# A change to a kernel

A Trainium2 kernel in raw Bass. Each change is traced through the code before it is run; then its result is given, and at the end why.

## The inputs

From the reference program:

~~~python
kernel_name = 'mk_conv_preact_d1_conv_nhwc128_34a615'
_drawn_inputs = setup_inputs
def setup_inputs(seed: int = 0):
    np.random.seed(seed)
    _w = jnp.asarray
    def _rec_inputs():
        import jax
        import jax.numpy as jnp
        _gk = jax.random.key(seed)
        x = -1.904e-05 + 0.9999 * jax.random.normal(jax.random.fold_in(_gk, 1), (8, 200, 288, 128), jnp.float32)
        return x
    x = _rec_inputs()
    def _L0_conv_setup():
        import jax, jax.numpy as jnp
        import numpy as np
        B, N, L, D, K = (8, 200, 288, 128, 128)
        key = jax.random.key(seed)
        ks = jax.random.split(key, 6)
        s = 1.0 / np.sqrt(D)
        return {'X': jax.random.normal(ks[0], (B, N, L, D), dtype=jnp.float32), 'pattern': jax.random.normal(ks[1], (K, D), dtype=jnp.float32), 'Wq': jax.random.normal(ks[2], (D, D), dtype=jnp.float32) * s, 'bq': jax.random.normal(ks[3], (D,), dtype=jnp.float32) * s, 'Wk': jax.random.normal(ks[4], (D, D), dtype=jnp.float32) * s, 'bk': jax.random.normal(ks[5], (D,), dtype=jnp.float32) * s}
    _L0_conv_all = _L0_conv_setup()
    _L0_conv_in = {k: v for k, v in _L0_conv_all.items() if k in ('pattern', 'Wq', 'bq', 'Wk', 'bk', )}
    del _L0_conv_all
    return {
        "x": x,
        "L0_conv_pattern": _L0_conv_in["pattern"],
        "L0_conv_Wq": _L0_conv_in["Wq"],
        "L0_conv_bq": _L0_conv_in["bq"],
        "L0_conv_Wk": _L0_conv_in["Wk"],
        "L0_conv_bk": _L0_conv_in["bk"],
    }
def setup_inputs(seed=0):
    import zlib
    import numpy as np
    out = dict(_drawn_inputs(seed))
    spreads = {}
    factors = {'L0_conv_bq': 4.64, 'L0_conv_bk': 8.0}
    for name, (base, spread) in spreads.items():
        noise = np.random.default_rng([zlib.crc32(name.encode()), seed]).standard_normal(out[name].shape)
        drawn = base * np.exp(spread * noise) if base else spread * noise
        out[name] = jnp.asarray(drawn.astype(out[name].dtype))
    for name, factor in factors.items():
        out[name] = (out[name] * factor).astype(out[name].dtype)
    return out
~~~

## The kernel

This version passes the check below.

~~~python
from contextlib import ExitStack
import concourse.bass as bass
from concourse import mybir
ALU = mybir.AluOpType
ACT = mybir.ActivationFunctionType
F32 = mybir.dt.float32
AX_X = mybir.AxisListType.X
P = 128
TILES = 3
GROUP_CHUNK = 3
CHUNK_T = TILES * GROUP_CHUNK
SLAB_CHUNKS = 5
SLABS = 10
SLAB_BUFS = 6
PAIRS = SLABS // 2
HELD_FROM = 7
CHUNKS = SLABS * SLAB_CHUNKS
HELD = (SLABS - HELD_FROM) * SLAB_CHUNKS
AGAIN = CHUNKS - HELD
XBUFS = 5
STEPS = CHUNKS * GROUP_CHUNK
NG = 32
EPS = 1e-5
RING = 3
BANKS = 2
LOWEST = -3.0e38
TURN_LAG = 3
MIX_LAG = 4
RECIP_LAG = 3
STATS_STEPS = 134
SUM_AT, MEAN_AT, SQUARES_AT, MOMENTS_AT, SCALE_AT = 137, 139, 142, 144, 147
POOL_VARIANCES_AT, POOL_SQUARES_AT, POOL_RSTD_AT = 133, 136, 141
NORM_PE, NORM_DVE, NORM_POOL = 3, 9, 4
def program(nc, x, pattern, Wq, bq, Wk, bk, out):
    B, H, W_, C = x.shape
    K = pattern.shape[0]
    assert C == P and K == P
    tokens = H * W_
    assert tokens == P * CHUNKS * CHUNK_T
    assert AGAIN % XBUFS == 0 and SLABS + SLAB_BUFS >= HELD_FROM + SLABS - HELD_FROM
    CW = C // NG
    W1 = C + 1
    inv_sqrt_d = float(C) ** -0.5
    half_count = 2 * SLAB_CHUNKS * CHUNK_T * CW // 2
    means = PAIRS * 2
    G = B * STEPS
    SPARE = TILES * K
    x_chunks = x.rearrange("b h w c -> (b h w c)").rearrange("(n p f) -> n p f", p=P, f=CHUNK_T * C)
    out_chunks = out.rearrange("b h w c -> (b h w c)").rearrange("(n p f) -> n p f", p=P, f=CHUNK_T * C)
    with ExitStack() as ctx:
        def sb(name, shape, dt=F32):
            return ctx.enter_context(nc.sbuf_tensor(name, shape, dt))
        def sem(name):
            return ctx.enter_context(nc.semaphore(name))
        slab = sb("slab", [P, SLAB_BUFS, SLAB_CHUNKS, CHUNK_T * C])
        x_sb = sb("x_sb", [P, XBUFS, CHUNK_T * C])
        xT_sb = sb("xT_sb", [P, RING, TILES * P])
        shift_sb = sb("shift_sb", [P, RING, TILES * K])
        top = sb("top", [P, RING, TILES])
        prob_sb = sb("prob_sb", [P, RING, TILES * P])
        y_sb = sb("y_sb", [P, RING, TILES * C])
        rsum = sb("rsum", [P, RING, TILES])
        ident = sb("ident", [P, P])
        mean_w = sb("mean_w", [P, P])
        pat_aug = sb("pat_aug", [P, W1])
        Wq_sb = sb("Wq_sb", [P, C])
        Wk_sb = sb("Wk_sb", [P, C])
        bq_sb = sb("bq_sb", [P, 1])
        bk_sb = sb("bk_sb", [P, 1])
        WkT_sb = sb("WkT_sb", [P, P])
        patT_sb = sb("patT_sb", [P, P])
        patkT_sb = sb("patkT_sb", [P, K])
        A_sb = sb("A_sb", [P, K])
        bias_c = sb("bias_c", [P, K])
        M_sb = sb("M_sb", [P, 2, K])
        bias_sb = sb("bias_sb", [P, K])
        stats = sb("stats", [P, NG, PAIRS, 6])
        mean_sum = sb("mean_sum", [P, NG])
        dev = sb("dev", [P, NG, means])
        dev2 = sb("dev2", [P, NG, means])
        spread = sb("spread", [P, NG, means])
        spread_sum = sb("spread_sum", [P, NG])
        by_channel = sb("by_channel", [P, 2, NG, CW])
        neg_mean = sb("neg_mean", [P, 1])
        var_eps = sb("var_eps", [P, 1])
        minus_half = sb("minus_half", [P, 1])
        part_weight = sb("part_weight", [P, NG])
        rstd = sb("rstd", [P, 1])
        def banks(name):
            return ctx.enter_context(nc.psum_tensor(name, [P, BANKS, 512], F32))
        xT_ps = banks("xT_ps")
        logit_ps = banks("logit_ps")
        turn_ps = banks("turn_ps")
        mix_ps = banks("mix_ps")
        x_turned = sem("x_turned")
        x_cols = sem("x_cols")
        logits_ready = sem("logits_ready")
        maxed = sem("maxed")
        shifted = sem("shifted")
        logits_turned = sem("logits_turned")
        probs = sem("probs")
        mixed = sem("mixed")
        recips = sem("recips")
        scaled = sem("scaled")
        added = sem("added")
        x_loaded = [sem(f"x_loaded{i}") for i in range(XBUFS)]
        out_stored = [sem(f"out_stored{i}") for i in range(2)]
        slab_loaded = [sem(f"slab_loaded{i}") for i in range(SLAB_BUFS)]
        pair_used = sem("pair_used")
        consts_loaded = sem("consts_loaded")
        pool_const = sem("pool_const")
        vec_const = sem("vec_const")
        set_pe = sem("set_pe")
        set_dve = sem("set_dve")
        norm_pe = sem("norm_pe")
        norm_dve = sem("norm_dve")
        norm_pool = sem("norm_pool")
        block = ctx.enter_context(nc.Block())
        def wait_group(eng, done, g):
            if g >= 0:
                eng.wait_ge(done, g + 1)
        def input_chunk(a):
            return AGAIN + a if a < HELD else a - HELD
        def chunk_place(b, a):
            if a < HELD:
                return slab[:, (SLABS * b + HELD_FROM + a // SLAB_CHUNKS) % SLAB_BUFS, a % SLAB_CHUNKS, :]
            return x_sb[:, (a - HELD) % XBUFS, :]
        def group_columns(g):
            b, k = divmod(g, STEPS)
            cols = slice(k % GROUP_CHUNK * TILES * C, (k % GROUP_CHUNK + 1) * TILES * C)
            return chunk_place(b, k // GROUP_CHUNK)[:, cols]
        def tile(ap, buf, t, width=P, step=P):
            return ap[:, buf, t * step:t * step + width]
        @block.sync
        def _(sp):
            def load_piece(b, j, i):
                buf = (SLABS * b + j) % SLAB_BUFS
                sp.dma_start(slab[:, buf, i, :],
                             x_chunks[b * CHUNKS + j * SLAB_CHUNKS + i]).then_inc(slab_loaded[buf], 16)
            def wait_pair(b, p):
                sp.wait_ge(pair_used, b * PAIRS + p + 1)
            def load_again(b, i):
                sp.dma_start(x_sb[:, i % XBUFS, :], x_chunks[b * CHUNKS + i]).then_inc(x_loaded[i % XBUFS], 16)
            def wait_stored(w):
                sp.wait_ge(out_stored[w % 2], (w // 2 + 1) * 16)
            for j in range(SLABS):
                if j >= SLAB_BUFS and j % 2 == 0:
                    wait_pair(0, (j - SLAB_BUFS) // 2)
                for i in range(SLAB_CHUNKS):
                    load_piece(0, j, i)
            for i in range(XBUFS):
                load_again(0, i)
            for j in range(3):
                if j != 1:
                    wait_pair(0, (j + SLABS - SLAB_BUFS) // 2)
                for i in range(SLAB_CHUNKS):
                    load_piece(1, j, i)
            def refill(w):
                b, a = divmod(w, CHUNKS)
                if a < HELD:
                    if b + 1 < B:
                        load_piece(b + 1, 3 + a // SLAB_CHUNKS, a % SLAB_CHUNKS)
                else:
                    nxt = a - HELD + XBUFS
                    if nxt < AGAIN:
                        load_again(b, nxt)
                    elif b + 1 < B:
                        load_again(b + 1, nxt - AGAIN)
            def load_ahead(b, a):
                at = a - 2 * SLAB_CHUNKS
                if at < 0 or at >= 7 * SLAB_CHUNKS:
                    return
                j, i = 6 + at // SLAB_CHUNKS, at % SLAB_CHUNKS
                to = b + 1 + j // SLABS
                if to >= B:
                    return
                if i == 0:
                    wait_pair(b + 1, (j - SLAB_BUFS) // 2)
                load_piece(to, j % SLABS, i)
            for w in range(B * CHUNKS):
                b, a = divmod(w, CHUNKS)
                wait_group(sp, added, w * GROUP_CHUNK + GROUP_CHUNK - 1)
                sp.dma_start(out_chunks[b * CHUNKS + input_chunk(a)],
                             chunk_place(b, a)).then_inc(out_stored[w % 2], 16)
                wait_stored(w)
                refill(w)
                load_ahead(b, a)
        @block.gpsimd
        def _(pool):
            pool.memset(part_weight[:, :], 1.0 / half_count).then_inc(pool_const, 1)
            pool.memset(ident[:, :], 0.0).then_inc(pool_const, 1)
            pool.memset(mean_w[:, :], 1.0 / (P * means)).then_inc(pool_const, 1)
            pool.memset(minus_half[:, :], -0.5).then_inc(pool_const, 1)
            pool.wait_ge(pool_const, 4)
            pool.affine_select(out=ident[:, :], in_=ident[:, :], compare_op=ALU.not_equal, fill=1.0,
                               base=0, pattern=[[-1, P]], channel_multiplier=1).then_inc(pool_const, 1)
            def own_variances(b):
                pool.wait_ge(norm_dve, b * NORM_DVE + 1)
                own = stats[:, :, :, :].rearrange("p g s (h f) -> p g (s h) f", f=3)[:, :, :, 2]
                weight = part_weight[:, :].unsqueeze(2).broadcast_to((P, NG, means))
                pool.tensor_tensor(spread[:, :, :], own, weight, ALU.mult).then_inc(norm_pool, 1)
            def squares(b):
                pool.wait_ge(norm_dve, b * NORM_DVE + 3)
                pool.tensor_tensor(dev2[:, :, :], dev[:, :, :], dev[:, :, :], ALU.mult).then_inc(norm_pool, 1)
                pool.wait_ge(norm_pool, b * NORM_POOL + 2)
                pool.tensor_tensor(spread[:, :, :], spread[:, :, :], dev2[:, :, :], ALU.add).then_inc(norm_pool, 1)
            def inverse_std(b):
                pool.wait_ge(norm_dve, b * NORM_DVE + 7)
                pool.tensor_tensor(rstd[:, :], var_eps[:, :], minus_half[:, :], ALU.pow).then_inc(norm_pool, 1)
            own_variances(0)
            squares(0)
            inverse_std(0)
            for g in range(G):
                b, k = divmod(g, STEPS)
                if b + 1 < B:
                    if k == POOL_VARIANCES_AT:
                        own_variances(b + 1)
                    if k == POOL_SQUARES_AT:
                        squares(b + 1)
                    if k == POOL_RSTD_AT:
                        inverse_std(b + 1)
                wait_group(pool, scaled, g)
                pool.tensor_tensor(group_columns(g), group_columns(g), y_sb[:, g % RING, :],
                                   ALU.add).then_inc(added, 1)
        @block.scalar
        def _(act):
            for dst, src in ((Wk_sb[:, :], Wk), (pat_aug[:, 0:C], pattern), (Wq_sb[:, :], Wq),
                             (bq_sb[:, :], bq.rearrange("(p a) -> p a", a=1)),
                             (bk_sb[:, :], bk.rearrange("(p a) -> p a", a=1))):
                act.dma_start(dst, src).then_inc(consts_loaded, 16)
            def evacuate_x(g):
                wait_group(act, logits_ready, g - RING)
                act.wait_ge(x_turned, g + 1)
                act.activation(xT_sb[:, g % RING, :], xT_ps[:, g % BANKS, 0:TILES * P],
                               ACT.Copy).then_inc(x_cols, 1)
            def scale(g):
                wait_group(act, added, g - RING)
                act.wait_ge(recips, g + 1)
                for t in range(TILES):
                    last = act.activation(tile(y_sb, g % RING, t), tile(mix_ps, g % BANKS, t, C, W1),
                                          ACT.Copy, scale=rsum[:, g % RING, t:t + 1])
                last.then_inc(scaled, 1)
            def exponential(g):
                wait_group(act, mixed, g - RING)
                act.wait_ge(logits_turned, g + 1)
                act.activation(prob_sb[:, g % RING, :], turn_ps[:, g % BANKS, 0:TILES * P],
                               ACT.Exp).then_inc(probs, 1)
            for s in range(G + MIX_LAG + 1):
                if s < G:
                    evacuate_x(s)
                if 0 <= s - MIX_LAG - 1 < G:
                    scale(s - MIX_LAG - 1)
                if 0 <= s - TURN_LAG < G:
                    exponential(s - TURN_LAG)
        @block.vector
        def _(dve):
            dve.memset(pat_aug[:, C:W1], 1.0).then_inc(vec_const, 1)
            dve.wait_ge(set_pe, 1)
            dve.tensor_copy(WkT_sb[:, :], xT_ps[:, 0, 0:P]).then_inc(set_dve, 1)
            dve.tensor_copy(patT_sb[:, :], xT_ps[:, 0, P:2 * P]).then_inc(set_dve, 1)
            dve.wait_ge(set_pe, 2)
            dve.tensor_scalar(patkT_sb[:, :], logit_ps[:, 0, 0:K], bk_sb[:, 0:1], None, ALU.add).then_inc(set_dve, 1)
            dve.wait_ge(set_pe, 3)
            dve.tensor_scalar(A_sb[:, :], turn_ps[:, 0, 0:K], inv_sqrt_d, None, ALU.mult).then_inc(set_dve, 1)
            dve.tensor_scalar(bias_c[:, :], turn_ps[:, 0, K:2 * K], inv_sqrt_d, None, ALU.mult).then_inc(set_dve, 1)
            def pair_stats(b, p, group):
                first = (SLABS * b + 2 * p) % SLAB_BUFS
                if group == 0:
                    for j in (2 * p, 2 * p + 1):
                        turn = (SLABS * b + j) // SLAB_BUFS + 1
                        dve.wait_ge(slab_loaded[(SLABS * b + j) % SLAB_BUFS], 16 * SLAB_CHUNKS * turn)
                view = slab[:, first:first + 2].rearrange("p s i (t g e) -> p (s i t) g e", g=NG, e=CW)
                done = dve.bn_stats(stats[:, group, p, :], view[:, :, group, :])
                if group == NG - 1:
                    done.then_inc(pair_used, 1)
            part = stats[:, :, :, :].rearrange("p g s (h f) -> p g (s h) f", f=3)
            def link(b, step, ins):
                ins.then_inc(norm_dve, 1)
                dve.wait_ge(norm_dve, b * NORM_DVE + step)
            def by_channels(b, step, i, s):
                link(b, step, dve.tensor_copy(by_channel[:, i], s[:, :].unsqueeze(2).broadcast_to((P, NG, CW))))
            def sum_of_means(b):
                dve.wait_ge(pair_used, (b + 1) * PAIRS)
                link(b, 1, dve.tensor_reduce(mean_sum[:, :], part[:, :, :, 1], AX_X, ALU.add))
                by_channels(b, 2, 0, mean_sum)
            def deviations(b):
                dve.wait_ge(norm_pe, b * NORM_PE + 1)
                mean = logit_ps[:, MEAN_AT % BANKS, SPARE:SPARE + NG].unsqueeze(2).broadcast_to((P, NG, means))
                link(b, 3, dve.tensor_tensor(dev[:, :, :], part[:, :, :, 1], mean, ALU.subtract))
            def sum_of_squares(b):
                dve.wait_ge(norm_pool, b * NORM_POOL + 3)
                link(b, 4, dve.tensor_reduce(spread_sum[:, :], spread[:, :, :], AX_X, ALU.add))
                by_channels(b, 5, 1, spread_sum)
            def moments(b):
                dve.wait_ge(norm_pe, b * NORM_PE + 2)
                got = logit_ps[:, MOMENTS_AT % BANKS, SPARE:SPARE + 2]
                link(b, 6, dve.tensor_scalar(neg_mean[:, :], got[:, 0:1], -1.0, None, ALU.mult))
                link(b, 7, dve.tensor_scalar(var_eps[:, :], got[:, 1:2], EPS, None, ALU.add))
            def scale_rows(b):
                dve.wait_ge(norm_pool, (b + 1) * NORM_POOL)
                link(b, 8, dve.tensor_scalar(M_sb[:, b % 2, :], A_sb[:, :], rstd[:, 0:1], None, ALU.mult))
            def bias(b):
                dve.wait_ge(norm_pe, b * NORM_PE + 3)
                link(b, 9, dve.tensor_tensor(bias_sb[:, :], logit_ps[:, 0, SPARE:SPARE + K], bias_c[:, :], ALU.add))
            def largest(g):
                for t in range(TILES):
                    own = tile(logit_ps, g % BANKS, t)
                    last = dve.tensor_tensor_reduce(own, own, bias_sb[:, :], 1.0, LOWEST, ALU.add, ALU.max,
                                                    top[:, g % RING, t:t + 1])
                last.then_inc(maxed, 1)
            def shift(g):
                wait_group(dve, logits_turned, g - RING)
                dve.wait_ge(maxed, g + 1)
                dve.tensor_tensor(shift_sb[:, g % RING, :].rearrange("p (t k) -> p t k", t=TILES),
                                  logit_ps[:, g % BANKS, 0:TILES * K].rearrange("p (t k) -> p t k", t=TILES),
                                  top[:, g % RING, :].unsqueeze(2).broadcast_to((P, TILES, K)),
                                  ALU.subtract).then_inc(shifted, 1)
            def reciprocal(g):
                wait_group(dve, scaled, g - RING)
                dve.wait_ge(mixed, g + 1)
                sums = mix_ps[:, g % BANKS, 0:TILES * W1].rearrange("p (t c) -> p t c", t=TILES)[:, :, C]
                dve.reciprocal(rsum[:, g % RING, :], sums).then_inc(recips, 1)
            def stats_due(b, k):
                if b + 1 >= B or k >= STATS_STEPS:
                    return []
                lo, hi = (PAIRS * NG * i // STATS_STEPS for i in (k, k + 1))
                return [divmod(i, NG) for i in range(lo, hi)]
            for p in range(PAIRS):
                for group in range(NG):
                    pair_stats(0, p, group)
            sum_of_means(0)
            deviations(0)
            sum_of_squares(0)
            moments(0)
            scale_rows(0)
            bias(0)
            for g in range(G):
                b, k = divmod(g, STEPS)
                due = stats_due(b, k)
                dve.wait_ge(logits_ready, g + 1)
                if k == 0 and b > 0:
                    bias(b)
                if k == MOMENTS_AT and b + 1 < B:
                    moments(b + 1)
                largest(g)
                for p, group in due[:1]:
                    pair_stats(b + 1, p, group)
                shift(g)
                if g >= RECIP_LAG:
                    reciprocal(g - RECIP_LAG)
                for p, group in due[1:]:
                    pair_stats(b + 1, p, group)
                if b + 1 < B:
                    if k == SUM_AT:
                        sum_of_means(b + 1)
                    if k == MEAN_AT:
                        deviations(b + 1)
                    if k == SQUARES_AT:
                        sum_of_squares(b + 1)
                    if k == SCALE_AT:
                        scale_rows(b + 1)
            for g in range(G - RECIP_LAG, G):
                reciprocal(g)
        @block.tensor
        def _(pe):
            pe.wait_ge(consts_loaded, 16 * 5)
            pe.wait_ge(pool_const, 5)
            pe.wait_ge(vec_const, 1)
            pe.transpose(xT_ps[:, 0, 0:P], Wk_sb[:, :], ident[:, :])
            pe.transpose(xT_ps[:, 0, P:2 * P], pat_aug[:, 0:C], ident[:, :]).then_inc(set_pe, 1)
            pe.wait_ge(set_dve, 2)
            pe.matmul(logit_ps[:, 0, 0:K], WkT_sb[:, :], patT_sb[:, :], start=True, stop=True).then_inc(set_pe, 1)
            pe.wait_ge(set_dve, 3)
            pe.matmul(turn_ps[:, 0, 0:K], Wq_sb[:, :], patkT_sb[:, :], start=True, stop=True)
            pe.matmul(turn_ps[:, 0, K:2 * K], bq_sb[:, :].broadcast_to((P, P)), patkT_sb[:, :],
                      start=True, stop=True).then_inc(set_pe, 1)
            pe.wait_ge(set_dve, 5)
            def mean_product(b):
                pe.wait_ge(norm_dve, b * NORM_DVE + 1)
                pe.matmul(logit_ps[:, MEAN_AT % BANKS, SPARE:SPARE + NG], mean_w[:, :], mean_sum[:, :],
                          start=True, stop=True).then_inc(norm_pe, 1)
            def moment_products(b):
                pe.wait_ge(norm_dve, b * NORM_DVE + 5)
                for i in range(2):
                    last = pe.matmul(logit_ps[:, MOMENTS_AT % BANKS, SPARE + i:SPARE + i + 1],
                                     by_channel[:, i].rearrange("p g e -> p (g e)"),
                                     mean_w[:, 0:1], start=True, stop=True)
                last.then_inc(norm_pe, 1)
            def bias_product(b):
                pe.wait_ge(norm_dve, b * NORM_DVE + 8)
                pe.matmul(logit_ps[:, 0, SPARE:SPARE + K], neg_mean[:, :].broadcast_to((P, P)),
                          M_sb[:, b % 2, :], start=True, stop=True).then_inc(norm_pe, 1)
            def turn_x(g):
                b, k = divmod(g, STEPS)
                a = k // GROUP_CHUNK
                if a >= HELD and k % GROUP_CHUNK == 0:
                    i = a - HELD
                    pe.wait_ge(x_loaded[i % XBUFS], (b * (AGAIN // XBUFS) + i // XBUFS + 1) * 16)
                wait_group(pe, x_cols, g - BANKS)
                x_now = group_columns(g)
                for t in range(TILES):
                    last = pe.transpose(tile(xT_ps, g % BANKS, t), x_now[:, t * C:(t + 1) * C], ident[:, :])
                last.then_inc(x_turned, 1)
            def logits(g):
                b, k = divmod(g, STEPS)
                wait_group(pe, shifted, g - BANKS)
                if b + 1 < B:
                    if k == MEAN_AT:
                        mean_product(b + 1)
                    if k == MEAN_AT + BANKS:
                        pe.wait_ge(norm_dve, (b + 1) * NORM_DVE + 3)
                    if k == MOMENTS_AT:
                        moment_products(b + 1)
                if k == 0 and b > 0:
                    bias_product(b)
                pe.wait_ge(x_cols, g + 1)
                for t in range(TILES):
                    last = pe.matmul(tile(logit_ps, g % BANKS, t), tile(xT_sb, g % RING, t), M_sb[:, b % 2, :],
                                     start=True, stop=True)
                last.then_inc(logits_ready, 1)
            def turn_logits(g):
                wait_group(pe, probs, g - BANKS)
                pe.wait_ge(shifted, g + 1)
                for t in range(TILES):
                    last = pe.transpose(tile(turn_ps, g % BANKS, t), tile(shift_sb, g % RING, t), ident[:, :])
                last.then_inc(logits_turned, 1)
            def mix(g):
                wait_group(pe, scaled, g - BANKS)
                pe.wait_ge(probs, g + 1)
                for t in range(TILES):
                    last = pe.matmul(tile(mix_ps, g % BANKS, t, W1, W1), tile(prob_sb, g % RING, t), pat_aug[:, :],
                                     start=True, stop=True)
                last.then_inc(mixed, 1)
            mean_product(0)
            moment_products(0)
            bias_product(0)
            pe.wait_ge(norm_dve, NORM_DVE)
            for s in range(G + MIX_LAG):
                if s < G:
                    turn_x(s)
                if 0 <= s - 1 < G:
                    logits(s - 1)
                if 0 <= s - TURN_LAG < G:
                    turn_logits(s - TURN_LAG)
                if 0 <= s - MIX_LAG < G:
                    mix(s - MIX_LAG)
_INS = ['x', 'L0_conv_pattern', 'L0_conv_Wq', 'L0_conv_bq', 'L0_conv_Wk', 'L0_conv_bk']
_OUTS = [((8, 200, 288, 128), 'float32')]
def kernel(**inputs):
    import numpy as _np
    import concourse.bacc as _bacc
    from concourse import mybir as _mybir
    from concourse.bass_utils import run_bass_kernel_spmd as _run
    nc = _bacc.Bacc("TRN2", target_bir_lowering=False, num_devices=1)
    arrays, args = {}, []
    for name in _INS:
        a = _np.ascontiguousarray(inputs[name])
        arrays[f"in_{name}_dram"] = a
        args.append(nc.dram_tensor(f"in_{name}_dram", a.shape, _mybir.dt.from_np(a.dtype), kind="ExternalInput").ap())
    for i, (shape, dtype) in enumerate(_OUTS):
        dt = _mybir.dt.from_np(_np.dtype(dtype))
        args.append(nc.dram_tensor(f"out_{i}_dram", shape, dt, kind="ExternalOutput").ap())
    program(nc, *args)
    r = _run(nc, [arrays], core_ids=[0])
    got = tuple(r.results[0][f"out_{i}_dram"] for i in range(len(_OUTS)))
    return got[0]
~~~

## The check

Each version is built for the chip and then run in the instruction-level simulator with its race detector on. The run must end, and the outputs must be finite and agree with the reference within bounds. A version can fail by a data race, a semaphore race, a deadlock, NaN or inf, wrong values, a read of memory that it has not written, or a refusal by the build. The simulator fills memory that was never written with NaN and refuses most reads of bytes that still belong to an earlier tile.

## Change 1, to the kernel above

~~~diff
--- before.py
+++ after.py
@@ -27,6 +27,8 @@
 TURN_LAG = 3
 MIX_LAG = 4
 RECIP_LAG = 3
+STORE_LAG = 7
+STORES = HELD + XBUFS
 STATS_STEPS = 134
 SUM_AT, MEAN_AT, SQUARES_AT, MOMENTS_AT, SCALE_AT = 137, 139, 142, 144, 147
 POOL_VARIANCES_AT, POOL_SQUARES_AT, POOL_RSTD_AT = 133, 136, 141
@@ -104,7 +106,7 @@
         scaled = sem("scaled")
         added = sem("added")
         x_loaded = [sem(f"x_loaded{i}") for i in range(XBUFS)]
-        out_stored = [sem(f"out_stored{i}") for i in range(2)]
+        out_stored = [sem(f"out_stored{i}") for i in range(STORES)]
         slab_loaded = [sem(f"slab_loaded{i}") for i in range(SLAB_BUFS)]
         pair_used = sem("pair_used")
         consts_loaded = sem("consts_loaded")
@@ -142,7 +144,7 @@
             def load_again(b, i):
                 sp.dma_start(x_sb[:, i % XBUFS, :], x_chunks[b * CHUNKS + i]).then_inc(x_loaded[i % XBUFS], 16)
             def wait_stored(w):
-                sp.wait_ge(out_stored[w % 2], (w // 2 + 1) * 16)
+                sp.wait_ge(out_stored[w % STORES], (w // STORES + 1) * 16)
             for j in range(SLABS):
                 if j >= SLAB_BUFS and j % 2 == 0:
                     wait_pair(0, (j - SLAB_BUFS) // 2)
@@ -179,9 +181,6 @@
                 load_piece(to, j % SLABS, i)
             for w in range(B * CHUNKS):
                 b, a = divmod(w, CHUNKS)
-                wait_group(sp, added, w * GROUP_CHUNK + GROUP_CHUNK - 1)
-                sp.dma_start(out_chunks[b * CHUNKS + input_chunk(a)],
-                             chunk_place(b, a)).then_inc(out_stored[w % 2], 16)
                 wait_stored(w)
                 refill(w)
                 load_ahead(b, a)
@@ -245,9 +244,16 @@
                 act.wait_ge(logits_turned, g + 1)
                 act.activation(prob_sb[:, g % RING, :], turn_ps[:, g % BANKS, 0:TILES * P],
                                ACT.Exp).then_inc(probs, 1)
-            for s in range(G + MIX_LAG + 1):
+            def store(w):
+                b, a = divmod(w, CHUNKS)
+                wait_group(act, added, w * GROUP_CHUNK + GROUP_CHUNK - 1)
+                act.dma_start(out_chunks[b * CHUNKS + input_chunk(a)],
+                              chunk_place(b, a)).then_inc(out_stored[w % STORES], 16)
+            for s in range(G + STORE_LAG):
                 if s < G:
                     evacuate_x(s)
+                if s >= STORE_LAG and (s - STORE_LAG) % GROUP_CHUNK == GROUP_CHUNK - 1:
+                    store((s - STORE_LAG) // GROUP_CHUNK)
                 if 0 <= s - MIX_LAG - 1 < G:
                     scale(s - MIX_LAG - 1)
                 if 0 <= s - TURN_LAG < G:
~~~

### Trace

1. The hunks in order.
 - Constants: `STORE_LAG = 7`, `STORES = HELD + XBUFS` = 15 + 5 = 20.
 - `out_stored`: 2 semaphores become 20.
 - `wait_stored`: index `w % 20`, target `(w // 20 + 1) * 16`.
 - SP main loop: the wait on `added` and the output DMA are removed; `wait_stored`, `refill`, `load_ahead` stay.
 - ACT: new `store(w)` waits on `added` and issues the output DMA. The loop bound goes from G + 5 to G + 7, with the store placed after `evacuate_x` and before `scale`.

2. Loop coverage. G = 8 * 150 = 1200 and there are 400 chunks. A store occurs when (s - 7) % 3 == 2, so store(w) sits at s = 3w + 9. The first is w = 0 at s = 9, a middle one is w = 100 at s = 309, and the last is w = 399 at s = 1206. `range(G + STORE_LAG)` ends at 1206, so the last is included. `scale` and `exponential` keep their `< G` guards, and the last scale (1199, at s = 1204) is still reached. Each chunk is stored once.

3. Does the store see the added data? `wait_group(act, added, 3w + 2)` waits for `added` >= 3w + 3. Pool is the only incrementer, one per group in order, and each increment is attached to its `tensor_tensor`. For w = 0 the target is 3, which covers all three groups of the chunk. A wait for the last group is not undermined by cores finishing separately, since the Trainium skill's GPSIMD page says completion needs all eight cores. The DMA's source and destination are the same expressions as before, SBUF to DRAM with no cast, and HWDGE from ACT is legal.

4. The removed SP wait on `added` also ordered SP's reloads. Is that order lost? SP now runs `wait_stored(w)` before `refill(w)`. The store was issued only after ACT passed `added`, and its 16 increments land only with its data. So the reload of a place still follows both the add and the store's read. For w = 15, x_sb slot 0 is reloaded with i = 5 only after store 15 has completed. For w = 0, slab 3 of batch 1 goes to buffer 13 % 6 = 1, and chunk 0 was held in buffer 7 % 6 = 1: the same place, after store 0.

5. Can one out_stored wait be met by two stores? The DMA page warns that two DMAs in flight on one semaphore mix their counts. Store w+20 shares a semaphore with store w, so it must be issued after SP has passed `wait_stored(w)`. Let a' be the position of w+20 in its batch.
 - a' >= 20: chunk w+20 is loaded by `refill(w+15)`. Example: chunk 20 (i = 5) is loaded at w = 15, after SP has waited for stores 0..15. PE waits on `x_loaded` before turning it, and everything up to `added` follows.
 - a' in 15..19, batch b >= 1: chunk 50b+15 (i = 0) is loaded by the previous batch's refill at a = 45, which is chunk 50b-5, exactly w. SP waits for w first, then loads. Tight, but ordered; 50b+19 pairs with 50b-1 in the same way.
 - a' in 0..14, batch b >= 1: these sit in slabs loaded at a = 15..29 of the previous batch, so their own load does not give the order. Groups are processed in order, though, and chunk 50b-1 (i = 34) was loaded by `refill(50b-6)`. The partner of 50b+14 is w = 50b-6, the largest in this range, so SP passed that wait before chunk 50b-1 could be turned. The partner of 50b is 50b-20, earlier still.
 
 Hence at each reuse the count is exactly (w // 20) * 16 before store w begins. For w = 399 the target is (19 + 1) * 16 = 320, reached by 20 stores: 19, 39, ..., 399. The semaphore race closes with the count of 20.

6. Deadlock inside ACT. At step s the store waits for `added(s-7)`, whose `scaled(s-7)` was issued at step s-2. That scale precedes it on ACT. The plain steady state has no cycle, but Pool pauses for normalisation, so those trips are walked by k:
 - Pool before 133 waits for `norm_dve` 1, set at the end of DVE 137. DVE 137 needs `mixed(134)`, thus `probs(134)` from ACT step 137, and `x_cols(137)`. The first store that waits past 133 is at s = 141 (added(134)). ACT step 137 is already complete.
 - Pool before 136 waits for step 3, at the end of DVE 139, which needs `mixed(136)` and so `probs(136)` from ACT step 139. PE's `mean_product` is in logits(139), PE step 140, needing ACT outputs up to step 139. The store at s = 141 wants only 134, and the one at s = 144 wants 137. No cycle.
 - Pool before 141 waits for step 7, at the start of DVE 144, which needs `logits_ready(144)` and hence `x_cols(144)`, issued at ACT step 144 ahead of that step's store. That store wants 137, free after DVE 139. The store at s = 147 wants 140, before the pause. The store at s = 150 wants 143, by which time ACT has issued everything through step 149. It closes.

7. Deadlock through SP and the loads. Store w at ACT step 3w+9 first needs `evacuate_x(3w+9)`, which is chunk w+3. That chunk, where x_sb serves it, was loaded by refill(w-2), whose store was at ACT step 3w+3, or, at positions 15 to 19 of its batch, still earlier. The refill for chunk w+5 is not needed by the store itself. With five x_sb slots the lag fits.

8. Does DVE's statistics work starve? Reaching ACT step 3w+9 needs DVE's reciprocal(3w+3), in its step 3w+6. Next-batch demands, with 160 pieces over 134 steps:
 - pair 1 starts at k = 27 and needs slab 3, refilled by a = 4 (DVE step 18).
 - pair 2 at k = 54 needs slab 5, by a = 14 (DVE step 48).
 - pair 3 at k = 81 needs slab 7, from `load_ahead` at a = 19 (DVE step 63).
 - pair 4 at k = 108 needs slab 9, at a = 29 (DVE step 93).
 
 `wait_pair` at a = 10 wants pair 0, finished near k = 26; the groups up to there lie in slabs. At a = 20 it wants pair 1, near k = 53. Chunks through 24 were refilled by w = 19, so k = 53 is reachable. At a = 40, pair 3 finishes near k = 107, below the chunks refilled. All demands have slack.

9. Startup and resources. ACT's constant loads use `consts_loaded` only, separate from the stores. ACT's first store comes after step 8, long after SP's prologue could finish. That prologue does not wait on ACT: its `wait_pair(0, ...)` calls are met by DVE's initial stats. Semaphores total 11 + 5 + 20 + 6 + 4 + 5 = 51 of the 256 on the core, of which some are reserved. SBUF is unchanged.

10. Weighing. The riskiest new access is reuse of `out_stored[w % STORES]` at the batch boundary, 50b-6 against 50b+14 and 50b-5 against 50b+15. It closes by `load_again` following `wait_stored(w)` on SP and by PE's wait on `x_loaded`. The ACT waits on `added` form no cycle. The forecast is that the version passes.

Verdict before the run: it passes the check (chance of passing: 91 in 100).

### Result

The version passed the check. It also gave the right result on a Trainium2 chip.

## Why change 1 passed

A near version failed with a semaphore race:

~~~text
SemaphoreRace: Activation (I-3793) increments semaphore 116:out_stored0 from 16 to 32 and is not ordered after SP (I-127)'s wait for it >= 16, which can be met by Activation (I-3723) (incremented it to 16) and also by this update: on hardware the wait may pass after either.
~~~

From that version to this one:

~~~diff
--- before.py
+++ after.py
@@ -29,4 +29,5 @@
 RECIP_LAG = 3
 STORE_LAG = 7
+STORES = HELD + XBUFS
 STATS_STEPS = 134
 SUM_AT, MEAN_AT, SQUARES_AT, MOMENTS_AT, SCALE_AT = 137, 139, 142, 144, 147
@@ -106,5 +107,5 @@
         added = sem("added")
         x_loaded = [sem(f"x_loaded{i}") for i in range(XBUFS)]
-        out_stored = [sem(f"out_stored{i}") for i in range(2)]
+        out_stored = [sem(f"out_stored{i}") for i in range(STORES)]
         slab_loaded = [sem(f"slab_loaded{i}") for i in range(SLAB_BUFS)]
         pair_used = sem("pair_used")
@@ -144,5 +145,5 @@
                 sp.dma_start(x_sb[:, i % XBUFS, :], x_chunks[b * CHUNKS + i]).then_inc(x_loaded[i % XBUFS], 16)
             def wait_stored(w):
-                sp.wait_ge(out_stored[w % 2], (w // 2 + 1) * 16)
+                sp.wait_ge(out_stored[w % STORES], (w // STORES + 1) * 16)
             for j in range(SLABS):
                 if j >= SLAB_BUFS and j % 2 == 0:
@@ -248,5 +249,5 @@
                 wait_group(act, added, w * GROUP_CHUNK + GROUP_CHUNK - 1)
                 act.dma_start(out_chunks[b * CHUNKS + input_chunk(a)],
-                              chunk_place(b, a)).then_inc(out_stored[w % 2], 16)
+                              chunk_place(b, a)).then_inc(out_stored[w % STORES], 16)
             for s in range(G + STORE_LAG):
                 if s < G:
~~~

The risk sits where `store(w)` on ACT increments a semaphore that SP's `wait_stored(w)` reads. Before the change, SP issued both, so its own program order put each store after the previous store's wait. That protection left with the removed SP lines.

The near version kept `out_stored[w % 2]`. ACT could issue store 2 without SP having passed its wait for store 0. The message shows this: Activation (I-3793) takes `out_stored0` from 16 to 32, unordered after SP's wait for >= 16. By the counts these are stores 2 and 0: only even stores increment `out_stored0`, by 16 each, and the wait for >= 16 is `wait_stored(0)`.

With `STORES = HELD + XBUFS` = 20, store w+20 cannot be reached before SP passes wait w. In x_sb, chunk w+20 is loaded by `refill(w+15)`, after that wait. At the boundary, chunk 50b+15 is loaded by `refill(50b-5)`, directly after `wait_stored(50b-5)`, its own partner. Positions 0 to 14 are ordered through chunk 50b-1, loaded by `refill(50b-6)`, while their latest partner is 50b-6. PE's wait on `x_loaded` and ACT's wait on `added` carry the order to the store.

The rule comes from the message, and the DMA page's warning about two DMAs in flight on one semaphore supports it.

The trace in hindsight. The forecast was right. Step 5 decided it: it asked whether two stores can meet one wait and closed all three ranges of positions, including the tight 50b-5 against 50b+15 pair. The recount covered the 20 increments to 320, the piece starts at k = 27, 54, 81 and 108, and the 51 semaphores.

Step 8 left out the pair wait at a = 30. It wants pair 2, finished at k = 80, in chunk 26, which was already refilled, so it closes too. Step 9's "long after SP's prologue could finish" is a timing guess; the absence of a cycle does not need it. The pass settles the deadlock doubts of steps 6 to 8 in the simulator, and the chip run gave the right result.

To carry over. When the DMA increments move to another queue than the waits, find for each pair of DMAs sharing a semaphore, where a wait counts the earlier one and not the later, the chain that orders the later issue after that wait, or after the increments that this wait counts. Check it where the ring of semaphores crosses a batch boundary.
